# A change to a kernel

A Trainium2 kernel in raw Bass. Each change is traced through the code before it is run; then its result is given, and at the end why.

## The inputs

From the reference program:

~~~python
kernel_name = 'mk_decoder_preln_d1_seqx_r4_54d5a9'
~~~

The reference program's inputs, by name, type and shape:

~~~text
x: float32 [128, 128, 256]
ctx_1024: float32 [128, 128, 256]
L0_attn_Wq: float32 [256, 64]
L0_attn_bq: float32 [64]
L0_attn_Wk: float32 [256, 64]
L0_attn_bk: float32 [64]
L0_attn_Wv: float32 [256, 64]
L0_attn_bv: float32 [64]
L0_attn_Wg: float32 [256, 64]
L0_attn_bg: float32 [64]
L0_attn_Wo: float32 [64, 256]
L0_attn_bo: float32 [256]
L0_xattn_Wq: float32 [256, 256]
L0_xattn_bq: float32 [256]
L0_xattn_Wk: float32 [256, 256]
L0_xattn_bk: float32 [256]
L0_xattn_Wv: float32 [256, 256]
L0_xattn_bv: float32 [256]
L0_xattn_Wo: float32 [256, 256]
L0_xattn_bo: float32 [256]
L0_ffn_attention_mask: float32 [4, 1, 1024, 1024]
L0_ffn_position_ids: int32 [4, 1024]
L0_ffn_router_w: float32 [256, 1]
L0_ffn_router_b: float32 [1]
L0_ffn_wq: float32 [256, 256]
L0_ffn_wk: float32 [256, 256]
L0_ffn_wv: float32 [256, 256]
L0_ffn_wo: float32 [256, 256]
L0_ffn_w1: float32 [256, 1024]
L0_ffn_w2: float32 [1024, 256]
L0_ffn_ln1: float32 [256]
L0_ffn_ln2: float32 [256]
~~~

## The kernel

This version passes the check below. Parts that the changes do not touch are left out, as marked.

~~~python
from contextlib import ExitStack
import numpy as np
import concourse.bass as bass
from concourse import mybir
F32 = mybir.dt.float32
BF16 = mybir.dt.bfloat16
I32 = mybir.dt.int32
U32 = mybir.dt.uint32
ALU = mybir.AluOpType
ACT = mybir.ActivationFunctionType
AX = mybir.AxisListType
P = 128
D = 256
DC = D // P
KV = 64
LN_EPS = 1e-5
def need(eng, sem, value):
    if isinstance(value, int) and value <= 0:
        return
    eng.wait_ge(sem, value)
# ... lines 21 to 24 left out
        for parity in range(2):
# ... lines 26 to 28 left out
def run_skewed(eng, units, lead, tail, body, drain=1):
# ... lines 30 to 35 left out
        for parity in range(2):
# ... lines 37 to 41 left out
class Chain:
    def __init__(self, eng, sem, base, value=0):
        self.eng, self.sem, self.base, self.n = eng, sem, base, value
    def step(self, instruction):
        instruction.then_inc(self.sem, 1)
        self.n += 1
        return self.n
# ... lines 49 to 52 left out
def gla_phase(nc, units, hbm, x_all, ident, load_after):
    with ExitStack() as ctx:
        sb = lambda name, shape, dt=F32: ctx.enter_context(nc.sbuf_tensor(name, shape, dt))
        ps = lambda name, shape, dt=F32: ctx.enter_context(nc.psum_tensor(name, shape, dt))
        sem = lambda name: ctx.enter_context(nc.semaphore(name))
        w_qkg = sb("g_w_qkg", [P, 3, DC, KV])
        w_v = sb("g_w_v", [P, DC, KV])
        w_o = sb("g_w_o", [KV + 1, D])
        b_qkg = sb("g_b_qkg", [P, 3])
        nb_kg = sb("g_nb_kg", [P, 2])
        b_v = sb("g_b_v", [P, 2, KV])
        mask_far = sb("g_mask_far", [P, P])
        mask_near = sb("g_mask_near", [P, 5, P], I32)
        mhalf = sb("g_mhalf", [P, 2])
# ... lines 67 to 76 left out
        XW = 4 * P + 6 * 2 * P
        X = sb("g_X", [P, 2, XW])
# ... lines 79 to 138 left out
        block = ctx.enter_context(nc.Block())
        @block.sync
        def _(sp):
            x_src = hbm["x"].rearrange("b t d -> t b d")
            def body(u, parity, last):
                need(sp, x_dma[parity], (u - parity) * 8)
                sp.dma_start(x_all[:, bass.ds(u * 2, 2), :], x_src[:, bass.ds(u * 2, 2), :]).then_inc(x_dma[parity], 16)
                if isinstance(u, int) and u == 0:
                    load_consts(sp)
            run_units(sp, units, 0, body)
            load_after(sp)
        LEAD, TAIL = 4, 4
        @block.gpsimd
        def _(eng):
# ... lines 153 to 156 left out
            def rstd_of(u, parity):
# ... lines 158 to 188 left out
        def _(eng):
            def norm_of(u, parity):
                need(eng, hT_ps, u - 1)
                eng.wait_ge(rstd_done, u + 1)
                for r in range(2):
                    last = eng.activation(hn[:, parity, r, :], x_all[:, u * 2 + r, :], ACT.Identity,
                                          bias=shift[:, parity, r:r + 1], scale=rstd[:, parity, r:r + 1])
                last.then_inc(hn_done, 1)
# ... lines 197 to 213 left out
            def body(i, parity, on):
                if on(3):
                    norm_of(i + 3, 1 - parity)
                if isinstance(i, int) and i == -2:
                    eng.wait_ge(w_dma, NW)
                    eng.activation(nb_kg[:], b_qkg[:, 1:3], ACT.Copy, scale=-1.0).then_inc(setup_a, 1)
# ... lines 220 to 228 left out
        def _(eng):
# ... lines 230 to 234 left out
            def v_of(u, parity):
                eng.wait_ge(q_done, u + 1)
                need(eng, O_ps, u - 1)
                eng.tensor_tensor(v[:, parity], psP[:, 3 * P:4 * P].rearrange("p (b n) -> p b n", b=2), b_v[:], ALU.add).then_inc(v_done, 1)
            def gates_of(u, parity):
# ... lines 240 to 242 left out
                eng.reciprocal(X[:, parity, P:3 * P], ekg[:, parity, :]).then_inc(gates_done, 1)
            def gated_query_of(u, parity):
                eng.wait_ge(gates_done, u + 1)
                eng.wait_ge(q_done, u + 1)
                eng.tensor_tensor(X[:, parity, 0:P], X[:, parity, 3 * P:4 * P], X[:, parity, 2 * P:3 * P], ALU.mult).then_inc(qg_done, 1)
            def level_of(u, parity, k):
# ... lines 249 to 260 left out
                eng.tensor_tensor(o, a, f, ALU.mult).then_inc(level_done if k < 5 else X_done, 1)
            def stats_of(u, parity, load_parity):
                eng.wait_ge(x_dma[load_parity], (u - load_parity) * 8 + 16)
                need(eng, stats_done, u)
                settle(eng, dve_tally)
                for r in range(2):
                    last = eng.bn_stats(stats[:, r, :], x_all[:, u * 2 + r, :])
                last.then_inc(bn_done, 1)
            def mean_of(u, parity):
                eng.wait_ge(bn_done, u + 1)
                need(eng, hn_done, u - 1)
                settle(eng, dve_tally)
                for r in range(2):
                    last = eng.bn_aggr(mv[:, parity, r, :], stats[:, r, :])
                last.then_inc(stats_done, 1)
            def mask_of(u, parity, k):
                out = A[:, parity]
                if k == 0:
                    eng.wait_ge(L_ps, u + 1)
                    need(eng, O_ps, u - 1)
                    eng.tensor_tensor(out, psL[:, :, 0, 0:P], mask_far[:].unsqueeze(1).broadcast_to([P, 2, P]), ALU.mult).then_inc(mask_step, 1)
# ... lines 282 to 285 left out
                eng.copy_predicated(out, mask_near[:, k - 1, :].unsqueeze(1).broadcast_to([P, 2, P]), tile).then_inc(mask_step if k < 5 else A_done, 1)
            def residual_of(u):
                eng.wait_ge(W_ps, u + 1)
                eng.tensor_tensor(x_all[:, bass.ds(u * 2, 2), :], psW[:].rearrange("p (b d) -> p b d", b=2),
                                  x_all[:, bass.ds(u * 2, 2), :], ALU.add).then_inc(x1_done, 1)
            def body(i, parity, on):
                other = 1 - parity
# ... lines 293 to 312 left out
        def _(eng):
# ... lines 314 to 338 left out
            def levels(u, parity):
# ... lines 340 to 342 left out
                def pair(r, query, key, s, t, out):
                    rows = slice(r * KV, (r + 1) * KV)
# ... lines 345 to 366 left out
            def project_out(u, parity):
                eng.wait_ge(oT_done, u + 1)
                need(eng, x1_done, u)
                for r in range(2):
                    last = eng.matmul(psW[:, r * D:(r + 1) * D], oT[:, parity, r, :], w_o[:], start=True, stop=True)
                last.then_inc(W_ps, 1)
# ... lines 373 to 385 left out
            run_skewed(eng, units, LEAD, TAIL, body)
HEADS = 16
HD = D // HEADS
VW = HD + 1
def xattn_weights(nc, ctx, hbm):
    W = {name: ctx.enter_context(nc.sbuf_tensor("a_" + name, shape, F32)) for name, shape in (
        ("w_q", [P, DC, D]), ("w_k", [P, DC, D]), ("w_v", [P, DC, D]), ("w_o", [P, DC, D]),
# ... lines 393 to 405 stand in the diff
    return W, load
def xattn_phase(nc, units, hbm, W, x_all, ident, ln3_mean, ln3_rstd, ln3_dot, loads_after):
    with ExitStack() as ctx:
# ... lines 409 to 416 stand in the diff
        ctx_in = sb("a_ctx", [P, 2, 2, D])
        stats = sb("a_stats", [P, 2, 6])
# ... lines 419 to 424 left out
        qz = sb("a_qz", [P, 2, 2, DC, 2, P])
        kT = sb("a_kT", [P, 2, DC, 2, P])
# ... lines 427 to 433 stand in the diff
        oT = sb("a_oT", [P, 2, DC, P])
        stats3 = sb("a_stats3", [P, 2, 6])
        mv3 = sb("a_mv3", [P, 2, 2])
        vare3 = sb("a_vare3", [P, 2])
        prod = sb("a_prod", [P, 2, D])
# ... lines 439 to 446 stand in the diff
        pool_tally = sem("a_pool_tally")
        setup_v = sem("a_setup_v")
# ... lines 449 to 468 left out
        k_ps = sem("a_k_ps")
        v_ps = sem("a_v_ps")
# ... lines 471 to 479 stand in the diff
        oT_done = sem("a_oT_done")
        wo_ps = sem("a_wo_ps")
# ... lines 482 to 484 left out
        block = ctx.enter_context(nc.Block())
        @block.sync
        def _(sp):
            c_src = hbm["ctx_1024"].rearrange("b t d -> t b d")
            def body(u, parity, last):
                need(sp, cT_ps, u - 1)
                sp.dma_start(ctx_in[:, parity], c_src[:, bass.ds(u * 2, 2), :]).then_inc(ctx_dma[parity], 16)
# ... lines 492 to 498 stand in the diff
            def rstd_of(u):
                eng.wait_ge(stats_done, u + 1)
                need(eng, hn_done, u)
                settle(eng, pool_tally)
# ... lines 503 to 516 stand in the diff
                eng.tensor_tensor(rows, rows, b_o[:].unsqueeze(1).broadcast_to([P, 2, D]), ALU.add).then_inc(bo_done, 1)
            def join(u, r):
                eng.wait_ge(parts_done, u * 2 + r + 1)
                eng.tensor_tensor(parts[:, 0], parts[:, 0], parts[:, 1], ALU.add).then_inc(joined, 1)
            def rstd3_of(u):
# ... lines 522 to 524 left out
                eng.tensor_scalar(vare3[:], mv3[:, :, 1], 1.0, LN_EPS, ALU.mult, ALU.add).then_inc(vare3_done, 1)
                eng.wait_ge(vare3_done, u + 1)
                eng.tensor_tensor(ln3_rstd[:, bass.ds(u * 2, 2)], vare3[:], mhalf[:], ALU.pow).then_inc(rstd3_done, 1)
            def route(u):
                eng.wait_ge(x2_done, 2 * u + 2)
                need(eng, dot_done, u)
# ... lines 531 to 549 stand in the diff
            eng.wait_ge(setup_v, 1)
            def rows_turned(u):
                eng.wait_ge(hT_ps, u + 1)
                need(eng, q_ps, u)
                eng.activation(hT[:], psA[:].rearrange("p (c b t) -> p c b t", c=DC, b=2), ACT.Copy).then_inc(hT_done, 1)
            def context_turned(u):
                eng.wait_ge(cT_ps, u + 1)
                need(eng, v_ps, u)
# ... lines 558 to 565 stand in the diff
                                              ACT.Identity, bias=qb_cols[:, odd, ch:ch + 1], scale=odd_scale[:, odd:odd + 1])
# ... lines 567 to 582 stand in the diff
                need(eng, oT_done, row * 2)
                for odd in range(2):
                    for what in range(2):
                        half = odd ^ what
# ... lines 587 to 607 stand in the diff
            eng.wait_ge(w_dma, NW)
# ... lines 609 to 614 stand in the diff
                need(eng, stats_done, u)
                for r in range(2):
                    last = eng.bn_stats(stats[:, r, :], x_all[:, u * 2 + r, :])
                last.then_inc(bn_done, 1)
            def mean_of(u):
                eng.wait_ge(bn_done, u + 1)
                need(eng, hn_done, u)
                settle(eng, dve_tally)
                for r in range(2):
                    last = eng.bn_aggr(mv[:, r, :], stats[:, r, :])
                last.then_inc(stats_done, 1)
            def norm_of(u):
                eng.wait_ge(stats_done, u + 1)
                need(eng, hT_ps, u)
                eng.wait_ge(rstd_done, u + 1)
                for r in range(2):
                    last = eng.tensor_scalar(hn[:, r, :], x_all[:, u * 2 + r, :], mv[:, r, 0:1],
# ... lines 632 to 641 stand in the diff
                for r in range(2):
                    for odd in range(2):
                        heads = v1[:, parity, r].rearrange("p (n k) m -> p n k m", k=2)[:, :, odd, odd * HD:(odd + 1) * HD]
                        own = lambda t: t.rearrange("p (n k i) -> p n k i", k=2, i=HD)[:, :, odd, :]
                        last = eng.tensor_tensor(heads, own(psB[:, r * D:(r + 1) * D]), own(b_v[:]), ALU.add)
                last.then_inc(v_done, 1)
            def normalise(u, r, ch):
# ... lines 649 to 657 left out
                eng.tensor_tensor(oT[:, r, ch, :], parts[:, 0, 0, ch * P:(ch + 1) * P], rden[:, ch, :], ALU.mult).then_inc(oT_done, 1)
            def residual(u, r):
                eng.wait_ge(wo_ps, u * 2 + r + 1)
                eng.wait_ge(bo_done, u + 1)
                row = x_all[:, u * 2 + r, :]
                eng.tensor_tensor(row, psC[:, r * D:(r + 1) * D], row, ALU.add).then_inc(x2_done, 1)
            def stats3_of(u):
                eng.wait_ge(x2_done, u * 2 + 2)
                need(eng, mean3_done, u)
                settle(eng, dve_tally)
                for r in range(2):
                    last = eng.bn_stats(stats3[:, r, :], x_all[:, u * 2 + r, :])
                last.then_inc(bn3_done, 1)
            def mean3_of(u):
                eng.wait_ge(bn3_done, u + 1)
                need(eng, kept_done, u)
                need(eng, vare3_done, u)
                settle(eng, dve_tally)
                for r in range(2):
                    last = eng.bn_aggr(mv3[:, r, :], stats3[:, r, :])
                last.then_inc(mean3_done, 1)
            def keep_of(u):
                eng.wait_ge(mean3_done, u + 1)
                eng.tensor_copy(ln3_mean[:, bass.ds(u * 2, 2)], mv3[:, :, 0]).then_inc(kept_done, 1)
            def dot_of(u):
# ... lines 683 to 719 stand in the diff
            eng.wait_ge(w_dma, NW)
            eng.wait_ge(setup_v, 1)
            def turn_rows(u):
                eng.wait_ge(hn_done, u + 1)
                need(eng, q_done, u)
                for ch in range(DC):
                    for r in range(2):
                        last = eng.transpose(psA[:, (ch * 2 + r) * P:(ch * 2 + r + 1) * P], hn[:, r, ch * P:(ch + 1) * P], ident[:])
                last.then_inc(hT_ps, 1)
            def turn_context(u, parity):
                eng.wait_ge(ctx_dma[parity], (u - parity) * 8 + 16)
                need(eng, v_done, u)
                for ch in range(DC):
                    for r in range(2):
                        last = eng.transpose(psB[:, (ch * 2 + r) * P:(ch * 2 + r + 1) * P], ctx_in[:, parity, r, ch * P:(ch + 1) * P], ident[:])
                last.then_inc(cT_ps, 1)
# ... lines 736 to 741 left out
            def queries(u):
                eng.wait_ge(hT_done, u + 1)
                eng.wait_ge(k_done, u + 1)
                features(psA, w_q, hT).then_inc(q_ps, 1)
            def keys(u):
                eng.wait_ge(cT_done, u + 1)
                eng.wait_ge(hT_done, u + 1)
                features(psA, w_k, cT).then_inc(k_ps, 1)
            def values(u, r):
                eng.wait_ge(cT_done, u + 1)
                for ch in range(DC):
                    last = eng.matmul(psB[:, r * D:(r + 1) * D], cT[:, ch, r, :], w_v[:, ch, :], start=ch == 0, stop=ch == DC - 1)
# ... lines 754 to 783 stand in the diff
                    for q in range(4):
                        last = eng.matmul(psO[32 * q:32 * q + 32, (2 * odd + ch) * P:(2 * odd + ch + 1) * P],
                                          v1[:, parity, r, 8 * ch + 2 * q + odd, :], pT[:, r, q, 2 * ch + odd, :],
                                          start=True, stop=True, tile_position=(0, 32 * q))
                if ch == 1:
                    last.then_inc(pv_ps, 1)
            def project_out(u, r):
                eng.wait_ge(oT_done, (u * 2 + r) * 2 + 2)
                need(eng, x2_done, u * 2 + r)
# ... lines 793 to 825 stand in the diff
FF = 1024
FC = FF // P
# ... lines 828 to 832 left out
def route_weights(nc, ctx, hbm, tiles):
    W = {name: ctx.enter_context(nc.sbuf_tensor("r_" + name, shape, dt)) for name, shape, dt in (
        ("router", [P, D], F32), ("router_b", [P, 1], F32), ("iota_p", [P, 1], F32), ("own_slot", [P, 2], F32),
        ("pos_i", [P, 4], I32), ("pos_own", [P, tiles, 4], F32), ("inv_freq", [P, HD // 2], F32))}
    W["dma"] = ctx.enter_context(nc.semaphore("r_w_dma"))
    W["count"] = 7 * 16
    def load(sp):
        for n, name in (("iota_p", "iota_p"), ("own_slot", "own_slot"), ("pos_i", "positions"), ("pos_own", "pos_own"), ("inv_freq", "inv_freq")):
            sp.dma_start(W[n][:], hbm[name]).then_inc(W["dma"], 16)
# ... lines 842 to 848 stand in the diff
        ps = lambda name, shape, dt=F32: ctx.enter_context(nc.psum_tensor(name, shape, dt))
        sem = lambda name: ctx.enter_context(nc.semaphore(name))
        router, router_b, iota_p, own_slot, pos_i, pos_own, inv_freq = (
            W[n] for n in ("router", "router_b", "iota_p", "own_slot", "pos_i", "pos_own", "inv_freq"))
        w_dma, NW = W["dma"], W["count"]
# ... lines 854 to 879 left out
        sel_done = sem("r_sel_done")
        pos_ps = sem("r_pos_ps")
# ... lines 882 to 887 stand in the diff
            sp.dma_start(scratch_idx.rearrange("(b r) -> b r", r=SLOTS), idx_f[:]).then_inc(scratch_out, 16)
            sp.dma_start(scratch_w.rearrange("(b r) -> b r", r=SLOTS), top[:]).then_inc(scratch_out, 16)
            sp.wait_ge(scratch_out, 32)
            sp.dma_start(idx_b[:], scratch_idx.partition_broadcast(P)).then_inc(scratch_in, 16)
            with nc.allow_non_contiguous_dma(reason="a slot on each partition"):
                sp.dma_start(idx_c[:], scratch_idx.rearrange("(i p) -> p i", p=P)).then_inc(scratch_in, 16)
                sp.dma_start(out["w_sel"][:], scratch_w.rearrange("(i p) -> p i", p=P)).then_inc(scratch_in, 16)
        @block.tensor
        def _(eng):
            eng.wait_ge(w_done, 1)
            eng.transpose(psW[:, 0:P], w_all[:], ident[:]).then_inc(wt_ps, 1)
            eng.wait_ge(top_done, 2)
            eng.transpose(psK[:, 0:P], keep[:], ident[:]).then_inc(keep_ps, 1)
# ... lines 901 to 905 left out
        def _(eng):
            eng.wait_ge(ang_done, 1)
            eng.activation(out["sin_cos"][:], ang[:], ACT.Sin)
        @block.vector
        def _(eng):
# ... lines 911 to 917 left out
            eng.tensor_scalar(w_all[:], w_all[:], router_b[:, 0:1], None, ALU.add).then_inc(w_done, 1)
# ... lines 919 to 953 left out
def ffn_weights(nc, ctx, hbm):
    W = {name: ctx.enter_context(nc.sbuf_tensor("f_" + name, shape, F32)) for name, shape in (
# ... lines 956 to 959 left out
    W["dma"] = ctx.enter_context(nc.semaphore("f_w_dma"))
    W["count"] = 5 * 16
    def load(sp):
        for n, name in (("outside", "outside"), ("odd_scale", "odd_scale"), ("own_rows", "own_rows"),
                        ("iota_p", "iota_p"), ("mhalf", "mhalf")):
            sp.dma_start(W[n][:], hbm[name]).then_inc(W["dma"], 16)
    return W, load
def ffn_phase(nc, hbm, rows, W, r_in, x_all, ident, scratch_idx, x_out):
    tiles = rows // ROWS_PER_TILE
    with ExitStack() as ctx:
        sb = lambda name, shape, dt=F32: ctx.enter_context(nc.sbuf_tensor(name, shape, dt))
        sem = lambda name: ctx.enter_context(nc.semaphore(name))
        W2 = 2
        w_q = sb("f_w_q", [P, DC, D])
        w_k = sb("f_w_k", [P, DC, D])
        w_v = sb("f_w_v", [P, DC, D])
        w_o = sb("f_w_o", [P, DC, D])
# ... lines 977 to 984 left out
        outside, odd_scale, own_rows, iota_p, mhalf = (
# ... lines 986 to 1001 left out
        qz = sb("f_qz", [P, W2, 2, DC, P])
        kT = sb("f_kT", [P, W2, DC, P])
# ... lines 1004 to 1009 left out
        ps = ctx.enter_context(nc.psum_tensor("f_ps", [P, W2, 4, 512], F32))
# ... lines 1011 to 1021 left out
        block = ctx.enter_context(nc.Block())
# ... lines 1023 to 1036 left out
        def _(sp):
            def slots_of(i):
                for w in range(W2):
                    used(sp, "sel_v", i, w)
                    sp.dma_start(idx_b[:, w, :], scratch_idx[bass.ds((i * W2 + w) * P, P)].partition_broadcast(P)).then_inc(idx_dma[w], 16)
# ... lines 1042 to 1050 left out
            sp.dma_start(mask[:], hbm["ffn_mask"]).then_inc(mask_dma, 16)
            for k in range(2):
                sp.dma_start(ln[:, k, :], hbm[f"L0_ffn_ln{k + 1}"].partition_broadcast(P)).then_inc(ln_dma, 16)
            sp.dma_start(iota_f[:], hbm["iota_f"]).then_inc(ln_dma, 16)
            for dst, name in ((w_q, "L0_ffn_wq"), (w_k, "L0_ffn_wk"), (w_v, "L0_ffn_wv"), (w_o, "ffn_wo_by_head"), (w_1, "L0_ffn_w1"), (w_2, "L0_ffn_w2")):
                sp.dma_start(dst[:], hbm[name].rearrange("(c p) n -> p c n", p=P)).then_inc(late_dma, 16)
# ... lines 1057 to 1060 left out
        def _(eng):
# ... lines 1062 to 1079 left out
        def _(eng):
# ... lines 1081 to 1096 left out
            def rows_turned(i):
                copy("hT_a", "hT_ps", i, lambda w: flat(hT, w), lambda w: bank(w, 2, 0, D))
# ... lines 1099 to 1127 left out
        def _(eng):
# ... lines 1129 to 1169 left out
            def body(i, last):
# ... lines 1171 to 1220 left out
                for w in range(W2):
                    done(eng, "wo_ps", i, w)
                    eng.tensor_tensor(flat(kT, w), bank(w, 2, 0, D), xs[:, w, :], ALU.add).then_inc(S["x1_v"], 1)
                for w in range(W2):
                    done(eng, "x1_v", i, w)
                    eng.tensor_tensor_reduce(hn[:, w, :], flat(kT, w), flat(kT, w), 1.0, 0.0, ALU.mult, ALU.add, ss[:, w, 1:2]).then_inc(S["ss2_v"], 1)
                for w in range(W2):
                    done(eng, "ss2_v", i, w)
                    done(eng, "rs2_p", i, w)
                    eng.scalar_tensor_tensor(hn[:, w, :], flat(kT, w), rs[:, w, 1:2], ln[:, 1, :], ALU.mult, ALU.mult).then_inc(S["hn2_v"], 1)
# ... lines 1231 to 1233 left out
                for w in range(W2):
                    done(eng, "w2_ps", i, w)
                    used(eng, "scat_b_ps", i, w)
                    eng.tensor_tensor(xo[:, w, :], bank(w, 2, 0, D), flat(kT, w), ALU.add).then_inc(S["xo_v"], 1)
                    done(eng, "xo_v", i, w)
                    eng.tensor_scalar(xo[:, w, :], xo[:, w, :], r_in["w_sel"][:, bass.ds(tile(i, w), 1)], None, ALU.mult).then_inc(S["proc_v"], 1)
                for half, (ready, finished) in enumerate((("scat_a_ps", "end_a_v"), ("scat_b_ps", "end_v"))):
                    for w in range(W2):
# ... lines 1242 to 1245 left out
                        eng.tensor_tensor(x_rows, ps[:, w, 0:2].rearrange("p b n -> p (b n)"), x_rows, ALU.add).then_inc(S[finished], 1)
# ... lines 1247 to 1252 left out
        def _(eng):
# ... lines 1254 to 1279 left out
            def turn_rows(i):
                for w in range(W2):
                    done(eng, "hn_v", i, w)
                    used(eng, "xo_v", i, w)
                    turned(bank(w, 2, 0, D), hn[:, w, :]).then_inc(S["hT_ps"], 1)
            def body(i, last):
# ... lines 1286 to 1298 left out
                for w in range(W2):
# ... lines 1300 to 1303 left out
                    for q in range(4):
                        rows_q = slice(32 * q, 32 * q + 32)
                        for k in range(4):
                            ch, odd = k // 2, k % 2
# ... lines 1308 to 1314 left out
                for w in range(W2):
                    done(eng, "pt_v", i, w)
                    settle(eng, pe_tally)
                    for at in range(HEADS):
                        q, ch, odd = at // 4, at % 4 // 2, at % 2
# ... lines 1320 to 1324 left out
                    ins.then_inc(S["pv_ps"], 1)
                for w in range(W2):
                    done(eng, "o_v", i, w)
                    turned(bank(w, 1, 0, D), qz[:, w, 0].rearrange("p c s -> p (c s)")).then_inc(S["oT_ps"], 1)
# ... lines 1329 to 1373 left out
def program(nc, hbm, x_out):
    rows = hbm["x"].shape[0]
    tiles = rows // ROWS_PER_TILE
    with ExitStack() as ctx:
        sb = lambda name, shape: ctx.enter_context(nc.sbuf_tensor(name, shape, F32))
        x_all = sb("x_all", [P, rows, D])
        ident = sb("ident", [P, P])
        norm = sb("norm3", [P, rows, 2])
        routed = {
# ... lines 1383 to 1387 left out
        scratch_idx = nc.dram_tensor("scratch_idx", [rows * SLOTS], F32).ap()
        f_weights, load_f = ffn_weights(nc, ctx, hbm)
        with ExitStack() as until_routed:
            ln3_mean = until_routed.enter_context(nc.sbuf_tensor("ln3_mean", [P, rows], F32))
            ln3_dot = until_routed.enter_context(nc.sbuf_tensor("ln3_dot", [P, rows], F32))
            r_weights, load_r = route_weights(nc, until_routed, hbm, tiles)
# ... lines 1394 to 1401 stand in the diff
    split = np.zeros((P, P), np.int64)
    for k in range(7):
        split[((i[:, None] ^ i[None, :]) >> k) > 0] = 1 << k
    before = i[:, None] < i[None, :]
    near = [(split == h) & before for h in (8, 4, 2, 1)] + [split == 0]
    own = i[:, None] // SLOTS % 2 == np.arange(2)[None, :]
    pos_own = np.zeros((P, rows // ROWS_PER_TILE, 4), np.float32)
    pos_own[:, 1:, 3] = 1.0
    pos_own[i, 0, np.minimum(i // SLOTS, 3)] = 1.0
    k = np.arange(32)
    same = (k[None, :] // SLOTS == (i[:, None] // SLOTS) % 2) & (k[None, :] % SLOTS != SLOTS - 1)
    freq = (1.0 / np.float32(10000.0) ** (np.arange(0, HD, 2, dtype=np.float32) / np.float32(HD))).astype(np.float32)
    odd = (i // HD) % 2
    return {
        "ident": np.eye(P, dtype=np.float32),
        "mask_far": ((split >= 16) & before).astype(np.float32),
# ... lines 1418 to 1423 stand in the diff
        "own_rows": (i[:, None] // SLOTS == np.arange(ROWS_PER_TILE)[None, :]).astype(np.float32),
        "own_slot": own.astype(np.float32),
        "pos_own": pos_own,
        "outside": np.where(same, 0.0, -1e30).astype(np.float32),
        "inv_freq": np.ascontiguousarray(np.broadcast_to(freq[None, :], (P, HD // 2))),
    }
def laid_out(inputs):
    a = {k: np.asarray(v) for k, v in inputs.items()}
    rows = a["x"].shape[0]
# ... lines 1433 to 1444 left out
def kernel(**inputs):
# ... lines 1446 to 1449 left out
    hbm = {k: nc.dram_tensor(f"in_{k}", a.shape, mybir.dt.from_np(a.dtype), kind="ExternalInput").ap() for k, a in arrays.items()}
# ... lines 1451 to 1454 left out
~~~

## The check

Each version is built for the chip and then run in the instruction-level simulator with its race detector on. The run must end, and the outputs must be finite and agree with the reference within bounds. A version can fail by a data race, a semaphore race, a deadlock, NaN or inf, wrong values, a read of memory that it has not written, or a refusal by the build. The simulator fills memory that was never written with NaN and refuses most reads of bytes that still belong to an earlier tile. The race detector takes semaphore waits and drains, with what follows from them, as order. Queue order serves between TensorE's matmuls and transposes, except in the row-tile case below; on another engine it does not order a compute instruction's write after an earlier compute instruction's read, whatever the distance. It also counts as data races, when nothing orders them, two engines on one PSUM bank and 32-partition quadrant, reads included; two matmuls from different row tiles of one tiling mode into one bank and quadrant; and two Pool instructions in which different Q7 cores both read or both write the same 16 partitions, the cores being counted from each operand's start partition. A wait on an engine's compute instruction covers its earlier compute instructions. Most reads of SBUF or PSUM bytes last written under another tensor's name are refused, padding included.

## Change 1, to the kernel above

~~~diff
--- before.py
+++ after.py
@@ -393,13 +393,13 @@
         ("b_cols", [P, 2, DC]),
         ("odd_scale", [P, 2]),
         ("half_rows", [P, 2]),
-        ("mhalf", [P, 2]), ("b_v", [P, D]), ("b_o", [P, D]), ("router", [P, D]))}
+        ("mhalf", [P, 2]), ("b_v", [P, D]), ("b_o", [P, D]), ("router", [P, D]), ("head_sel", [P, 4]))}
     W["dma"] = ctx.enter_context(nc.semaphore("a_w_dma"))
-    W["count"] = 11 * 16
+    W["count"] = 12 * 16
     def load(sp):
         for n, name in (("w_q", "Wq"), ("w_k", "Wk"), ("w_v", "Wv"), ("w_o", "Wo")):
             sp.dma_start(W[n][:], hbm["L0_xattn_" + name].rearrange("(c p) n -> p c n", p=P)).then_inc(W["dma"], 16)
-        for n, name in (("b_cols", "xattn_bias_cols"), ("odd_scale", "odd_scale"), ("half_rows", "half_rows"), ("mhalf", "mhalf")):
+        for n, name in (("b_cols", "xattn_bias_cols"), ("odd_scale", "odd_scale"), ("half_rows", "half_rows"), ("mhalf", "mhalf"), ("head_sel", "head_sel")):
             sp.dma_start(W[n][:], hbm[name]).then_inc(W["dma"], 16)
         for n, name in (("b_v", "L0_xattn_bv"), ("b_o", "L0_xattn_bo"), ("router", "router")):
             sp.dma_start(W[n][:], hbm[name].partition_broadcast(P)).then_inc(W["dma"], 16)
@@ -409,8 +409,8 @@
         sb = lambda name, shape, dt=F32: ctx.enter_context(nc.sbuf_tensor(name, shape, dt))
         ps = lambda name, shape, dt=F32: ctx.enter_context(nc.psum_tensor(name, shape, dt))
         sem = lambda name: ctx.enter_context(nc.semaphore(name))
-        w_q, w_k, w_v, w_o, b_cols, odd_scale, half_rows, mhalf, b_v, b_o, router = (
-            W[n] for n in ("w_q", "w_k", "w_v", "w_o", "b_cols", "odd_scale", "half_rows", "mhalf", "b_v", "b_o", "router"))
+        w_q, w_k, w_v, w_o, b_cols, odd_scale, half_rows, mhalf, b_v, b_o, router, head_sel = (
+            W[n] for n in ("w_q", "w_k", "w_v", "w_o", "b_cols", "odd_scale", "half_rows", "mhalf", "b_v", "b_o", "router", "head_sel"))
         w_dma, NW = W["dma"], W["count"]
         qb_cols = sb("a_qb_cols", [P, 2, DC])
         ident_bf = sb("a_ident_bf", [P, P], BF16)
@@ -427,7 +427,9 @@
         qz_bf = sb("a_qz_bf", [P, 2, 2, DC, 2, P], BF16)
         k_bf = sb("a_k_bf", [P, 2, DC, 2, P], BF16)
         v1 = sb("a_v1", [P, 2, 2, HEADS, 2 * HD])
-        nmax = sb("a_nmax", [P, 2, 4], BF16)
+        nmax = sb("a_nmax", [P, P], BF16)
+        nmaxT = sb("a_nmaxT", [P, P], BF16)
+        head_row = sb("a_head_row", [P, 4], BF16)
         pT = sb("a_pT", [P, 2, 4, 4, P])
         parts = sb("a_parts", [P, 2, 2, 2 * P])
         rden = sb("a_rden", [P, 2, P])
@@ -439,8 +441,8 @@
         psA = ps("a_psA", [P, 512])
         psB = ps("a_psB", [P, 512])
         psC = ps("a_psC", [P, 512])
-        psM = [ps(f"a_psM{i}", [P, 512]) for i in range(2)]
-        psE = [ps(f"a_psE{i}", [P, 512]) for i in range(2)]
+        psM = ps("a_psM", [P, 2, 512])
+        psE = ps("a_psE", [P, 2, 512])
         psO = ps("a_psO", [P, 512])
         ctx_dma = [sem("a_ctx_even"), sem("a_ctx_odd")]
         dve_tally = sem("a_dve_tally")
@@ -471,9 +473,12 @@
         q_done = sem("a_q_done")
         k_done = sem("a_k_done")
         v_done = sem("a_v_done")
-        qk_bf_done = sem("a_qk_bf_done")
+        k_bf_done = sem("a_k_bf_done")
+        q_bf_done = sem("a_q_bf_done")
         max_ps = sem("a_max_ps")
         nmax_done = sem("a_nmax_done")
+        nmaxT_ps = sem("a_nmaxT_ps")
+        nmaxT_done = sem("a_nmaxT_done")
         score_ps = sem("a_score_ps")
         p_done = sem("a_p_done")
         pv_ps = sem("a_pv_ps")
@@ -492,7 +497,7 @@
             run_units(sp, units, 0, body)
             for load in loads_after:
                 load(sp)
-        LEAD, TAIL, DRAIN = 2, 2, 2
+        LEAD, TAIL, DRAIN = 3, 3, 2
         @block.gpsimd
         def _(eng):
             eng.wait_ge(w_dma, NW)
@@ -503,14 +508,16 @@
                 eng.tensor_scalar(vare[:], mv[:, :, 1], 1.0, LN_EPS, ALU.mult, ALU.add).then_inc(vare_done, 1)
                 eng.wait_ge(vare_done, u + 1)
                 eng.tensor_tensor(rstd[:], vare[:], mhalf[:], ALU.pow).then_inc(rstd_done, 1)
-            def narrow(u, parity):
-                need(eng, max_ps, 8 * (u - 1))
+            def narrow_keys(u, parity):
+                need(eng, max_ps, 4 * (u - 1))
                 eng.wait_ge(k_done, u + 1)
                 settle(eng, pool_tally)
-                eng.tensor_scalar(k_bf[:, parity], kT[:, parity], 1.0, 0.0, ALU.mult, ALU.add)
+                eng.tensor_scalar(k_bf[:, parity], kT[:, parity], 1.0, 0.0, ALU.mult, ALU.add).then_inc(k_bf_done, 1)
+            def narrow_queries(u, parity):
+                need(eng, max_ps, 4 * (u - 1))
                 eng.wait_ge(q_done, u + 1)
                 settle(eng, pool_tally)
-                eng.tensor_scalar(qz_bf[:, parity], qz[:, parity], 1.0, 0.0, ALU.mult, ALU.add).then_inc(qk_bf_done, 1)
+                eng.tensor_scalar(qz_bf[:, parity], qz[:, parity], 1.0, 0.0, ALU.mult, ALU.add).then_inc(q_bf_done, 1)
             def bias_out(u):
                 eng.wait_ge(hn_done, u + 1)
                 rows = x_all[:, bass.ds(u * 2, 2), :]
@@ -531,19 +538,22 @@
                 eng.tensor_tensor(prod[:], x_all[:, bass.ds(u * 2, 2), :],
                                   router[:].unsqueeze(1).broadcast_to([P, 2, D]), ALU.mult).then_inc(prod_done, 1)
             def body(i, parity, on):
+                if on(1):
+                    narrow_keys(i + 1, 1 - parity)
+                if on(-1):
+                    join(i - 1, 1)
                 if on(-2):
                     route(i - 2)
-                if on(-1):
-                    join(i - 1, 1)
                 if on(1):
-                    narrow(i + 1, 1 - parity)
-                    bias_out(i + 1)
+                    narrow_queries(i + 1, 1 - parity)
+                if on(2):
+                    bias_out(i + 2)
                 if on(0):
                     join(i, 0)
-                if on(2):
-                    rstd_of(i + 2)
                 if on(-2):
                     rstd3_of(i - 2)
+                if on(3):
+                    rstd_of(i + 3)
             run_skewed(eng, units, LEAD, TAIL, body, DRAIN)
         @block.scalar
         def _(eng):
@@ -558,8 +568,8 @@
                 eng.activation(cT[:], psB[:].rearrange("p (c b t) -> p c b t", c=DC, b=2), ACT.Copy).then_inc(cT_done, 1)
             def queries(u, parity):
                 eng.wait_ge(q_ps, u + 1)
-                need(eng, score_ps, 8 * (u - 1))
-                need(eng, qk_bf_done, u - 1)
+                need(eng, score_ps, 4 * (u - 1))
+                need(eng, q_bf_done, u - 1)
                 for odd in range(2):
                     for ch in range(DC):
                         last = eng.activation(qz[:, parity, odd, ch], psA[:, ch * 2 * P:(ch + 1) * 2 * P].rearrange("p (b t) -> p b t", b=2),
@@ -567,16 +577,22 @@
                 last.then_inc(q_done, 1)
             def keys(u, parity):
                 eng.wait_ge(k_ps, u + 1)
-                need(eng, score_ps, 8 * (u - 1))
-                need(eng, qk_bf_done, u - 1)
+                need(eng, score_ps, 4 * (u - 1))
+                need(eng, k_bf_done, u - 1)
                 for ch in range(DC):
                     last = eng.activation(kT[:, parity, ch], psA[:, ch * 2 * P:(ch + 1) * 2 * P].rearrange("p (b t) -> p b t", b=2),
                                           ACT.Identity, bias=b_cols[:, 1, ch:ch + 1])
                 last.then_inc(k_done, 1)
+            def maxima_turned(u, j):
+                pair = slice(64 * (j % 2), 64 * (j % 2) + 64)
+                eng.wait_ge(nmaxT_ps, u * 4 + j + 1)
+                need(eng, score_ps, u * 4 + j - 1)
+                eng.activation(nmaxT[pair, :], psM[pair, 0, 0:P], ACT.Copy).then_inc(nmaxT_done, 1)
             def weights(u, j):
-                eng.wait_ge(score_ps, u * 8 + j + 1)
-                need(eng, pv_ps, (u - 1) * 2 + j // 4 + 1)
-                eng.activation(pT[:, j // 4, j % 4], psE[j % 2][:].rearrange("p (k t) -> p k t", k=4), ACT.Exp).then_inc(p_done, 1)
+                r, pair = j // 2, j % 2
+                eng.wait_ge(score_ps, u * 4 + j + 1)
+                need(eng, pv_ps, (u - 1) * 2 + r + 1)
+                eng.activation(pT[:, r, 2 * pair:2 * pair + 2], psE[:].rearrange("p q (k t) -> p q k t", k=4), ACT.Exp).then_inc(p_done, 1)
             def parts_of(u, r):
                 row = u * 2 + r
                 eng.wait_ge(pv_ps, row + 1)
@@ -587,21 +603,29 @@
                         last = eng.activation(parts[:, odd, what], psO[:, odd * 2 * P:(odd + 1) * 2 * P], ACT.Copy, scale=half_rows[:, half:half + 1])
                 last.then_inc(parts_done, 1)
             def body(i, parity, on):
-                for j in range(8):
-                    if on(0):
-                        weights(i, j)
-                    if j == 0 and on(1):
-                        context_turned(i + 1)
-                    if j == 1 and on(1):
-                        rows_turned(i + 1)
-                    if j == 1 and on(-1):
-                        parts_of(i - 1, 1)
-                    if j == 5 and on(0):
-                        parts_of(i, 0)
-                    if j == 2 and on(1):
-                        keys(i + 1, 1 - parity)
-                    if j == 4 and on(1):
-                        queries(i + 1, 1 - parity)
+                other = 1 - parity
+                if on(1):
+                    context_turned(i + 1)
+                    rows_turned(i + 1)
+                if on(0):
+                    maxima_turned(i, 0)
+                    weights(i, 0)
+                if on(-1):
+                    parts_of(i - 1, 1)
+                if on(0):
+                    maxima_turned(i, 1)
+                if on(1):
+                    keys(i + 1, other)
+                if on(0):
+                    weights(i, 1)
+                if on(1):
+                    queries(i + 1, other)
+                if on(0):
+                    maxima_turned(i, 2)
+                    weights(i, 2)
+                    parts_of(i, 0)
+                    maxima_turned(i, 3)
+                    weights(i, 3)
             run_skewed(eng, units, LEAD, TAIL, body, DRAIN)
         @block.vector
         def _(eng):
@@ -609,6 +633,8 @@
             for odd in range(2):
                 eng.tensor_scalar(qb_cols[:, odd, :], b_cols[:, 0, :], odd_scale[:, odd:odd + 1], None, ALU.mult)
             eng.tensor_copy(ident_bf[:], ident[:])
+            eng.tensor_copy(head_row[:], head_sel[:])
+            eng.memset(nmax[:], 0.0)
             eng.memset(v1[:], 1.0).then_inc(setup_v, 1)
             eng.wait_ge(setup_v, 1)
             def stats_of(u):
@@ -632,10 +658,11 @@
                                              rstd[:, r:r + 1], ALU.subtract, ALU.mult)
                 last.then_inc(hn_done, 1)
             def maxima(u, j):
-                eng.wait_ge(max_ps, u * 8 + j + 1)
-                need(eng, score_ps, u * 8 + j - 1)
-                eng.tensor_reduce(nmax[:, j % 2, :], psM[j % 2][:].rearrange("p (k s) -> p k s", k=4), AX.X, ALU.max,
-                                  negate=True).then_inc(nmax_done, 1)
+                eng.wait_ge(max_ps, u * 4 + j + 1)
+                need(eng, nmaxT_ps, u * 4 + j)
+                pair = 64 * (j % 2)
+                out = nmax[:, pair:pair + 64].rearrange("p (q c) -> p q c", c=32)[:, :, 0:4]
+                eng.tensor_reduce(out, psM[:].rearrange("p q (k s) -> p q k s", k=4), AX.X, ALU.max, negate=True).then_inc(nmax_done, 1)
             def values(u, parity):
                 eng.wait_ge(v_ps, u + 1)
                 need(eng, pv_ps, 2 * (u - 1))
@@ -683,37 +710,37 @@
                 eng.wait_ge(prod_done, u + 1)
                 eng.tensor_reduce(ln3_dot[:, bass.ds(u * 2, 2)], prod[:], AX.X, ALU.add).then_inc(dot_done, 1)
             def body(i, parity, on):
-                for j in range(8):
-                    if j < 7 and on(0):
-                        maxima(i, j + 1)
-                    if j == 7 and on(1):
-                        maxima(i + 1, 0)
-                    if j == 0:
-                        if on(1):
-                            norm_of(i + 1)
-                    if j in (0, 1) and on(-1):
-                        normalise(i - 1, 0, j)
-                    if j == 1 and on(-2):
-                        residual(i - 2, 1)
-                    if j == 2 and on(-2):
-                        stats3_of(i - 2)
-                    if j in (3, 4) and on(-1):
-                        normalise(i - 1, 1, j - 3)
-                    if j == 4 and on(-1):
-                        residual(i - 1, 0)
-                    if j == 5:
-                        if on(-2):
-                            mean3_of(i - 2)
-                        if on(2):
-                            stats_of(i + 2)
-                    if j == 6:
-                        if on(-2):
-                            keep_of(i - 2)
-                            dot_of(i - 2)
-                        if on(2):
-                            mean_of(i + 2)
-                    if j == 7 and on(1):
-                        values(i + 1, 1 - parity)
+                if on(0):
+                    maxima(i, 1)
+                if on(-1):
+                    normalise(i - 1, 0, 0)
+                    normalise(i - 1, 0, 1)
+                if on(0):
+                    maxima(i, 2)
+                if on(2):
+                    norm_of(i + 2)
+                if on(-2):
+                    residual(i - 2, 1)
+                    stats3_of(i - 2)
+                if on(0):
+                    maxima(i, 3)
+                if on(-1):
+                    normalise(i - 1, 1, 0)
+                    normalise(i - 1, 1, 1)
+                if on(1):
+                    values(i + 1, 1 - parity)
+                    maxima(i + 1, 0)
+                if on(-1):
+                    residual(i - 1, 0)
+                if on(-2):
+                    mean3_of(i - 2)
+                if on(3):
+                    stats_of(i + 3)
+                if on(-2):
+                    keep_of(i - 2)
+                    dot_of(i - 2)
+                if on(3):
+                    mean_of(i + 3)
             run_skewed(eng, units, LEAD, TAIL, body, DRAIN)
         @block.tensor
         def _(eng):
@@ -754,30 +781,38 @@
                 if r == 1:
                     last.then_inc(v_ps, 1)
             def rough_scores(u, parity, j):
-                r, q = j // 4, j % 4
-                rows = slice(32 * q, 32 * q + 32)
-                eng.wait_ge(qk_bf_done, u + 1)
-                need(eng, nmax_done, u * 8 + j - 1)
+                r, pair = j // 2, j % 2
+                eng.wait_ge(k_bf_done, u + 1)
+                eng.wait_ge(q_bf_done, u + 1)
+                need(eng, nmaxT_done, u * 4 + j)
                 for ch in range(DC):
                     for odd in range(2):
                         k = ch * 2 + odd
-                        last = eng.matmul(psM[j % 2][:, k * P:(k + 1) * P], qz_bf[rows, parity, odd, ch, r, :], k_bf[rows, parity, ch, r, :],
-                                          start=True, stop=True)
+                        for b in range(2):
+                            rows = slice(64 * pair + 32 * b, 64 * pair + 32 * b + 32)
+                            last = eng.matmul(psM[:, b, k * P:(k + 1) * P], qz_bf[rows, parity, odd, ch, r, :], k_bf[rows, parity, ch, r, :],
+                                              start=True, stop=True)
                 last.then_inc(max_ps, 1)
+            def turn_maxima(u, j):
+                eng.wait_ge(nmax_done, u * 4 + j + 1)
+                eng.matmul(psM[:, 0, 0:P], nmax[:], ident_bf[:], start=True, stop=True).then_inc(nmaxT_ps, 1)
             def scores(u, parity, j):
-                r, q = j // 4, j % 4
-                rows = slice(32 * q, 32 * q + 32)
-                need(eng, p_done, u * 8 + j - 1)
-                eng.wait_ge(nmax_done, u * 8 + j + 1)
+                r, pair = j // 2, j % 2
+                need(eng, p_done, u * 4 + j)
+                for ch in range(DC):
+                    for b in range(2):
+                        rows = slice(64 * pair + 32 * b, 64 * pair + 32 * b + 32)
+                        eng.matmul(psE[:, b, ch * 2 * P:(ch + 1) * 2 * P], kT[rows, parity, ch, r, :], qz[rows, parity, :, ch, r, :],
+                                   start=ch == 0, stop=False, skip_group_check=True)
+                eng.wait_ge(nmaxT_done, u * 4 + j + 1)
                 for k in range(4):
-                    eng.matmul(psE[j % 2][:, k * P:(k + 1) * P], nmax[:, j % 2, k:k + 1].broadcast_to([P, P]), ident_bf[:],
-                               start=k == 0, stop=False, skip_group_check=True)
-                for ch in range(DC):
-                    last = eng.matmul(psE[j % 2][:, ch * 2 * P:(ch + 1) * 2 * P], kT[rows, parity, ch, r, :], qz[rows, parity, :, ch, r, :],
-                                      start=False, stop=True, skip_group_check=True)
+                    for b in range(2):
+                        rows = slice(64 * pair + 32 * b, 64 * pair + 32 * b + 32)
+                        last = eng.matmul(psE[:, b, k * P:(k + 1) * P], head_row[rows, k:k + 1].broadcast_to([32, P]), nmaxT[rows, :],
+                                          start=False, stop=True, skip_group_check=True)
                 last.then_inc(score_ps, 1)
             def weigh(u, parity, r, ch):
-                eng.wait_ge(p_done, u * 8 + r * 4 + 4)
+                eng.wait_ge(p_done, u * 4 + r * 2 + 2)
                 eng.wait_ge(v_done, u + 1)
                 need(eng, parts_done, u * 2 + r)
                 for odd in range(2):
@@ -793,33 +828,40 @@
                 for ch in range(DC):
                     last = eng.matmul(psC[:, r * D:(r + 1) * D], oT[:, r, ch, :], w_o[:, ch, :], start=ch == 0, stop=ch == DC - 1)
                 last.then_inc(wo_ps, 1)
+            def step(i, parity, on, j):
+                if on(0):
+                    turn_maxima(i, j)
+                    scores(i, parity, j)
+                if j < 3 and on(0):
+                    rough_scores(i, parity, j + 1)
+                if j == 3 and on(1):
+                    rough_scores(i + 1, 1 - parity, 0)
             def body(i, parity, on):
                 other = 1 - parity
-                for j in range(8):
-                    if j < 7 and on(0):
-                        rough_scores(i, parity, j + 1)
-                    if j == 7 and on(1):
-                        rough_scores(i + 1, other, 0)
-                    if on(0):
-                        scores(i, parity, j)
-                    if j == 0 and on(1):
-                        turn_context(i + 1, other)
-                    if j == 1 and on(1):
-                        turn_rows(i + 1)
-                    if j in (0, 1) and on(-1):
-                        weigh(i - 1, other, 1, j)
-                    if j in (4, 5) and on(0):
-                        weigh(i, parity, 0, j - 4)
-                    if j == 2 and on(1):
-                        keys(i + 1)
-                    if j == 3 and on(-1):
-                        project_out(i - 1, 0)
-                    if j == 4 and on(1):
-                        queries(i + 1)
-                    if j in (5, 6) and on(1):
-                        values(i + 1, j - 5)
-                    if j == 7 and on(-1):
-                        project_out(i - 1, 1)
+                step(i, parity, on, 0)
+                if on(-1):
+                    weigh(i - 1, other, 1, 0)
+                    weigh(i - 1, other, 1, 1)
+                if on(1):
+                    keys(i + 1)
+                step(i, parity, on, 1)
+                if on(-1):
+                    project_out(i - 1, 0)
+                if on(1):
+                    queries(i + 1)
+                step(i, parity, on, 2)
+                if on(0):
+                    weigh(i, parity, 0, 0)
+                    weigh(i, parity, 0, 1)
+                if on(1):
+                    values(i + 1, 0)
+                    values(i + 1, 1)
+                step(i, parity, on, 3)
+                if on(2):
+                    turn_context(i + 2, parity)
+                    turn_rows(i + 2)
+                if on(-1):
+                    project_out(i - 1, 1)
             run_skewed(eng, units, LEAD, TAIL, body, DRAIN)
 SLOTS = 16
 ROWS_PER_TILE = P // SLOTS
@@ -842,7 +884,7 @@
         for n, name in (("router", "router"), ("router_b", "L0_ffn_router_b")):
             sp.dma_start(W[n][:], hbm[name].partition_broadcast(P)).then_inc(W["dma"], 16)
     return W, load
-def route_phase(nc, hbm, rows, W, out, ln3_mean, ln3_dot, ident, scratch_idx):
+def route_phase(nc, hbm, rows, W, out, ln3_mean, ln3_dot, ident, scratch_idx, gla_sems):
     tiles = rows // ROWS_PER_TILE
     with ExitStack() as ctx:
         sb = lambda name, shape, dt=F32: ctx.enter_context(nc.sbuf_tensor(name, shape, dt))
@@ -882,6 +924,9 @@
         ang_done = sem("r_ang_done")
         block = ctx.enter_context(nc.Block())
         scratch_w = nc.dram_tensor("scratch_w", [rows * SLOTS], F32).ap()
+        @block.gpsimd
+        def _(eng):
+            eng.sem_clear(gla_sems)
         @block.sync
         def _(sp):
             sp.wait_ge(top_done, 1)
@@ -1394,8 +1439,9 @@
             with ExitStack() as until_attended:
                 a_weights, load_a = xattn_weights(nc, until_attended, hbm)
                 gla_phase(nc, rows // 2, hbm, x_all, ident, load_a)
+                freed = list(nc.released_uncleared_semaphores)
                 xattn_phase(nc, rows // 2, hbm, a_weights, x_all, ident, ln3_mean, norm[:, :, 0], ln3_dot, (load_r, load_f))
-            route_phase(nc, hbm, rows, r_weights, routed, ln3_mean, ln3_dot, ident, scratch_idx)
+            route_phase(nc, hbm, rows, r_weights, routed, ln3_mean, ln3_dot, ident, scratch_idx, range(min(freed), max(freed) + 1))
         ffn_phase(nc, hbm, rows, f_weights, routed, x_all, ident, scratch_idx, x_out)
 def shape_constants(rows):
     i = np.arange(P)
@@ -1418,6 +1464,7 @@
         "mask_near": np.ascontiguousarray(np.stack(near, 1).astype(np.int32)),
         "odd_scale": np.stack([(odd == 0) * HD ** -0.5, (odd == 1) * HD ** -0.5], 1).astype(np.float32),
         "half_rows": np.stack([odd == 0, odd == 1], 1).astype(np.float32),
+        "head_sel": (i[:, None] % 32 == np.arange(4)[None, :]).astype(np.float32),
         "mhalf": np.full((P, 2), -0.5, np.float32),
         "iota_p": i[:, None].astype(np.float32),
         "iota_f": np.ascontiguousarray(np.broadcast_to(i[None, :], (P, P)).astype(np.float32)),
~~~

### Trace

1. The hunks, in order.
 - `head_sel` joins the weights, and the count goes from 11\*16 to 12\*16.
 - `nmax` becomes [P,P] bf16, and `nmaxT` and `head_row` are new.
 - `psM` and `psE` become [P,2,512] tensors.
 - `qk_bf_done` splits into `k_bf_done` and `q_bf_done`; `nmaxT_ps` and `nmaxT_done` are new.
 - LEAD and TAIL go from 2 to 3.
 - Pool: `narrow` splits in two and the order changes.
 - ACT: `maxima_turned`, `weights` and the body change.
 - DVE: setup, `maxima` and the body change.
 - PE: `rough_scores`, `turn_maxima`, `scores`, `weigh` and the body change.
 - `route_phase` gets `sem_clear(gla_sems)`; `program` captures `freed`; `shape_constants` gets `head_sel`.

2. Load count: 4 matrices, 5 plain constants and 3 broadcasts make 12 DMAs, or 192, which equals NW. `head_row` is copied from `head_sel` on DVE after `w_dma`. `nmax` is zeroed before the `v1` memset that raises `setup_v`, and PE, ACT and DVE all wait for `setup_v`. Every first read has a writer under the same name.

3. PSUM size: psA, psB and psC take 3 banks, psM 2, psE 2 and psO 1, which is 8. Each matmul stays in one bank (`psM[:, b, ...]` and `psE[:, b, ...]`, at most 256 columns of bank b). SBUF grows by about half a KiB, so a sum is skipped.

4. Do different row tiles meet in one bank? In `rough_scores`, rows start at 64\*pair+32\*b and go to bank b. For j=0, rows 0 go to bank 0 and rows 32 to bank 1; for j=1, rows 64 go to bank 0 and rows 96 to bank 1. Between those, `need(eng, nmaxT_done, u * 4 + j)` requires ACT's read of turn j-1, which itself followed `max_ps` of j-1. `turn_maxima` uses all 128 rows on bank 0 after `nmax_done`, hence after the rough matmuls completed. In `scores`, bank b sees one row tile per j, and the next j waits `p_done` 4u+j, the `weights` of j-1. No overlap there.

5. psM readers: DVE reads both banks in `maxima` j; ACT reads bank 0 in `maxima_turned` j. The chain is max_ps, nmax_done, nmaxT_ps, nmaxT_done, rough j+1, max_ps. ACT and DVE never read it together.

6. Are `nmax` and `nmaxT` overwritten early? `maxima` needs nmaxT_ps 4u+j, so turn j-1 has read. `maxima_turned` needs score_ps 4u+j-1, which covers scores j-2, the last reader of that half. For u=0, j=2 the value is 1; for u=1, j=0 it is 3, the third scores call. Both are exact.

7. Values: `maxima` writes columns 64p+32b+k. After `nmax.T @ ident`, row 64p+32b+k holds head k's negated maximum over queries. `head_row[rows, k]` is 1 at partition%32==k, so the broadcast matmul adds row k on every output partition. Rows 4..31 are zeros from the memset, so no 0\*NaN arises. A bf16 value through an identity is exact, and the ACT copy back to bf16 is exact. k=ch\*2+odd agrees in rough, scores and `weigh`. `weights` writes pT q=2\*pair+b, which `weigh` reads as q with tile 32q.

8. The accumulate bits in psE: for each bank, `start=ch == 0` clears the whole bank's bits and writes columns 0..255. The ch=1 matmul finds clear bits and overwrites 256..511. Then the head matmuls add over set bits. The Trainium skill's PSUM page describes exactly this: `first_mm` only on the first matmul in the bank, with later groups on disjoint columns. All 512 columns are covered before ACT reads.

9. Double buffers: `weigh` waits p_done 4u+2 and 4u+4, the 2 and 4 `weights` calls needed. `keys`/`queries` on ACT need score_ps 4(u-1), all of unit u-2, and the matching bf16 conversion of u-2. `narrow_*` needs max_ps 4(u-1). `pT` reuse waits (u-1)\*2+r+1. All are consistent with four steps per unit.

10. Deadlock, middle trip i.
 - PE step 0: turn(i,0) needs `maxima(i,0)`, done by DVE in i-1. ACT's `context_turned(i+1)` and `rows_turned(i+1)` need PE's turns at the end of i-1. Then ACT turns and weighs 0, and rough(i,1) goes out.
 - `parts_of(i-1,1)` needs oT_done 4i-2, from DVE `normalise(i-1,0,1)` after `maxima(i,1)`; available.
 - PE `project_out(i-1,0)` needs x2_done 2i-2, from `residual(i-2,1)`, after `maxima(i,2)`, whose rough was issued in step 1. `norm_of(i+2)` before it needs hT_ps i+2 and rstd_done i+3, both from trip i-1.
 - `parts_of(i,0)` needs oT_done 4i, from `normalise(i-1,1,1)` after `maxima(i,3)`; rough(i,3) needs only maxima_turned(i,2), which ACT issues before `parts_of(i,0)`. Pool's join(i-1,1) follows narrow_keys, whose k_done comes from ACT without needing that join.
 - `project_out(i-1,1)` needs `residual(i-1,0)`, behind `maxima(i+1,0)`, whose rough(i+1,0) is in step 3, and q_bf_done i+2 follows ACT's queries.
 No cycle.

11. Moved turns: `turn_context(i+2)` needs v_done i+2, DVE's read of psB for unit i+1, issued before `maxima(i+1,0)`. `turn_rows(i+2)` needs q_done i+2, so psA is free. `cT` and `hT` are guarded by v_ps and q_ps. psC halves share a bank, but each `project_out` waits x2_done of the previous residual. Parity of i+2 is `parity`, as passed.

12. First and last trips: unit 0 gets stats at -3, norm and turns at -2, keys, queries, values and rough(0,0) at -1, scores at 0. The farthest trailing call is -2, matched by DRAIN 2. How `run_skewed` joins an odd LEAD and TAIL to its two-parity loop is in left-out lines; it remains undecided.

13. `x_all`: `bias_out(i+2)` waits hn_done i+3, after stats and norm have read the rows; `residual` waits bo_done; `route` waits x2_done. `mv` and `rstd` reuse wait hn_done. The normalise guard on `oT` is in left-out lines.

14. `sem_clear`: `freed` is read right after `gla_phase`, when only its semaphores were released; `a_w_dma`, `r_w_dma` and `f_w_dma` were taken before it. Could the min-to-max range hold a live one? Those taken inside the phase are taken in one run, so none is shown in between. The clear runs in the route block, after two block ends, so no GLA wait is pending. How the allocator hands numbers out is not printed.

15. Forecast: no printed line yields a fault. The riskiest new access is the reuse of psM bank 0 by turn, ACT and the next row tile, closed by `need(eng, nmaxT_done, u * 4 + j)`. What remains is the unseen odd-LEAD loop split and the semaphore range. A pass is expected.

Verdict before the run: it passes the check (chance of passing: 75 in 100).

### Result

The version passed the check. It also gave the right result on a Trainium2 chip.

## Why change 1 passed

A near version deadlocked:

~~~text
DeadlockException: Deadlock detected!
simulate(): machine quiescent with 44 timeline(s) still parked — deadlock:
  core 0 I-1837: parked on SemWait { wait: SyncWait { sync_type: semaphore, id: 154, ant_name: Some("a_stats_done"), wait_mode: sem_ge_imm, wait_value: Some(6), wait_reg: None }, receive_overhead_ns: 8 }
  core 0 I-2300: parked on SemWait { wait: SyncWait { sync_type: semaphore, id: 177, ant_name: Some("a_oT_done"), wait_mode: sem_ge_imm, wait_value: Some(10), wait_reg: None }, receive_overhead_ns: 8 }
[cut]
~~~

From that version to this one:

~~~diff
--- before.py
+++ after.py
@@ -543,4 +543,6 @@
                 if on(-1):
                     join(i - 1, 1)
+                if on(-2):
+                    route(i - 2)
                 if on(1):
                     narrow_queries(i + 1, 1 - parity)
@@ -549,9 +551,8 @@
                 if on(0):
                     join(i, 0)
+                if on(-2):
+                    rstd3_of(i - 2)
                 if on(3):
                     rstd_of(i + 3)
-                if on(-2):
-                    rstd3_of(i - 2)
-                    route(i - 2)
             run_skewed(eng, units, LEAD, TAIL, body, DRAIN)
         @block.scalar
@@ -884,5 +885,5 @@
             sp.dma_start(W[n][:], hbm[name].partition_broadcast(P)).then_inc(W["dma"], 16)
     return W, load
-def route_phase(nc, hbm, rows, W, out, ln3_mean, ln3_dot, ident, scratch_idx):
+def route_phase(nc, hbm, rows, W, out, ln3_mean, ln3_dot, ident, scratch_idx, gla_sems):
     tiles = rows // ROWS_PER_TILE
     with ExitStack() as ctx:
@@ -924,4 +925,7 @@
         block = ctx.enter_context(nc.Block())
         scratch_w = nc.dram_tensor("scratch_w", [rows * SLOTS], F32).ap()
+        @block.gpsimd
+        def _(eng):
+            eng.sem_clear(gla_sems)
         @block.sync
         def _(sp):
@@ -1436,6 +1440,7 @@
                 a_weights, load_a = xattn_weights(nc, until_attended, hbm)
                 gla_phase(nc, rows // 2, hbm, x_all, ident, load_a)
+                freed = list(nc.released_uncleared_semaphores)
                 xattn_phase(nc, rows // 2, hbm, a_weights, x_all, ident, ln3_mean, norm[:, :, 0], ln3_dot, (load_r, load_f))
-            route_phase(nc, hbm, rows, r_weights, routed, ln3_mean, ln3_dot, ident, scratch_idx)
+            route_phase(nc, hbm, rows, r_weights, routed, ln3_mean, ln3_dot, ident, scratch_idx, range(min(freed), max(freed) + 1))
         ffn_phase(nc, hbm, rows, f_weights, routed, x_all, ident, scratch_idx, x_out)
 def shape_constants(rows):
~~~

The narrowest place is the order of two queues, Pool and Vector. In a body trip Vector issues `stats_of(i + 3)`, `keep_of(i - 2)`, `dot_of(i - 2)` and only then `mean_of(i + 3)`. `dot_of` waits on `prod_done`, which Pool's `route` raises. Pool's `rstd_of(i + 3)` waits `eng.wait_ge(stats_done, u + 1)`, which `mean_of(i + 3)` raises.

So `route(i - 2)` must precede `rstd_of(i + 3)` on Pool, and here it does: it follows `join(i - 1, 1)`. Its `x2_done` value 2(i-2)+2 comes from `residual(i - 2, 1)`, which Vector issues before `dot_of`.

The near version put `rstd_of(i + 3)` ahead of `rstd3_of(i - 2)` and `route(i - 2)`. The first trip with both sides active is i = 2: `rstd_of(5)` waits for `a_stats_done` 6, the printed value of I-1837. `mean_of(5)` stands behind `dot_of(0)`, which waits for `route(0)`, behind `rstd_of(5)`.

I-2300's `a_oT_done` 10 is a follower. By the printed order it is likely `parts_of(2, 1)` in trip 3, whose `normalise` calls Vector never reaches. `project_out(2, 0)` waits for the same value, but it stands behind `turn_maxima(3, 1)`, which needs `maxima(3, 1)` from that same unreached Vector trip.

The rule, from the code and the message: each engine issues its waits in order, so a cross-queue cycle never clears.

The trace in hindsight. The forecast was right. One phrase in step 7 is off: `maxima` reduces over the keys, and the turned row holds one negated maximum per query, not a maximum over queries. Its conclusion stands. 

Step 10 carried the deadlock verdict, and its values recount correctly: 4i-2, 2i-2 and 4i. It says "No cycle" after tracing PE, ACT and parts of Vector and Pool. It never places Pool's `route(i - 2)` against `rstd_of(i + 3)`, nor `dot_of(i - 2)` against `mean_of(i + 3)`, the loop that hung the near version. Steps 4 to 8 close the bank, row-tile and accumulate-bit risks with the right lines.

Step 12 left the odd LEAD split undecided and step 14 guessed at semaphore numbering. The pass settles both for this build and these inputs. Step 13's `oT` guard rests on left-out lines.

To carry over. When software-pipelined stages are reordered on one engine, pair each cross-engine wait with the producer's position in the other engine's queue, taking in units of different age within one trip. Test the first trip in which the oldest and the newest unit are both active.
